# A change to a kernel

A Trainium2 kernel in raw Bass. Each change is traced through the code before it is run; then its result is given, and at the end why.

## The inputs

The reference program's inputs, by name, type and shape:

~~~text
x: float32 [8, 256, 512]
ctx_2048: float32 [8, 256, 512]
mask_Bx1x2048_bf1: bool [8, 1, 512]
L0_xattn_Wq: float32 [256, 256]
L0_xattn_bq: float32 [256]
L0_xattn_Wk: float32 [256, 256]
L0_xattn_bk: float32 [256]
L0_xattn_Wv: float32 [256, 256]
L0_xattn_bv: float32 [256]
L1_xattn_ln1_w: float32 [512]
L1_xattn_ln1_b: float32 [512]
L1_xattn_ln2_w: float32 [512]
L1_xattn_ln2_b: float32 [512]
L1_xattn_maa_x: float32 [512]
L1_xattn_maa_w1: float32 [512, 160]
L1_xattn_maa_w2: float32 [5, 32, 512]
L1_xattn_maa_stack: float32 [1, 5, 512]
L1_xattn_time_decay: float32 [512]
L1_xattn_td_w1: float32 [512, 64]
L1_xattn_td_w2: float32 [64, 512]
L1_xattn_u: float32 [32, 16, 1]
L1_xattn_Wr: float32 [512, 512]
L1_xattn_Wk: float32 [512, 512]
L1_xattn_Wv: float32 [512, 512]
L1_xattn_Wg: float32 [512, 512]
L1_xattn_Wo: float32 [512, 512]
L1_xattn_gn_w: float32 [512]
L1_xattn_gn_b: float32 [512]
L1_xattn_ffn_maa_k: float32 [512]
L1_xattn_ffn_maa_r: float32 [512]
L1_xattn_Wfk: float32 [512, 512]
L1_xattn_Wfr: float32 [512, 512]
L1_xattn_Wfv: float32 [512, 512]
L2_xattn_ln1_scale: float32 [512]
L2_xattn_ln1_offset: float32 [512]
L2_xattn_wq1: float32 [512, 2048]
L2_xattn_bq1: float32 [2048]
L2_xattn_wk1: float32 [512, 2048]
L2_xattn_bk1: float32 [2048]
L2_xattn_wv1: float32 [512, 2048]
L2_xattn_bv1: float32 [2048]
L2_xattn_wo1: float32 [2048, 512]
L2_xattn_bo1: float32 [512]
L2_xattn_bias_k1: float32 [1, 1, 16, 128]
L2_xattn_bias_v1: float32 [1, 1, 16, 128]
L2_xattn_ln2_scale: float32 [512]
L2_xattn_ln2_offset: float32 [512]
L2_xattn_wq2: float32 [512, 2048]
L2_xattn_bq2: float32 [2048]
L2_xattn_wk2: float32 [512, 2048]
L2_xattn_bk2: float32 [2048]
L2_xattn_wv2: float32 [512, 2048]
L2_xattn_bv2: float32 [2048]
L2_xattn_wo2: float32 [2048, 512]
L2_xattn_bo2: float32 [512]
L2_xattn_bias_k2: float32 [1, 1, 16, 128]
L2_xattn_bias_v2: float32 [1, 1, 16, 128]
L2_xattn_ln_mlp_scale: float32 [512]
L2_xattn_ln_mlp_offset: float32 [512]
L2_xattn_w_fc1: float32 [512, 2048]
L2_xattn_b_fc1: float32 [2048]
L2_xattn_w_fc2: float32 [2048, 512]
L2_xattn_b_fc2: float32 [512]
L3_xattn_theta_w: float32 [128, 256]
L3_xattn_theta_b: float32 [128]
L3_xattn_phi_w: float32 [128, 256]
L3_xattn_phi_b: float32 [128]
L3_xattn_g_w: float32 [128, 256]
L3_xattn_g_b: float32 [128]
L3_xattn_w_w: float32 [256, 128]
L3_xattn_w_b: float32 [256]
L3_xattn_bn_gamma: float32 [256]
L3_xattn_bn_beta: float32 [256]
L3_xattn_bn_mean: float32 [256]
L3_xattn_bn_var: float32 [256]
~~~

## The kernel

This version passes the check below. Parts that the changes do not touch are left out, as marked.

~~~python
from contextlib import ExitStack
import concourse.bass as bass
from concourse import mybir
B, L, E = 8, 256, 512
P = 128
EC = E // P
LC = L // P
LN_EPS = 1e-5
H0, D0 = 16, L // 16
G0 = 4
HG = H0 // G0
CG = HG * D0
# ... lines 13 to 24 left out
AHEAD = 128
# ... lines 26 to 28 left out
def layer0(nc, x, xT, ctx, mask_row, mask_col, wqk, qkb, aug, wv, bv, mask_sel, ident_in, x1T):
    with ExitStack() as stack:
        def sb(name, shape, dt=F32):
            return stack.enter_context(nc.sbuf_tensor("a_" + name, shape, dt))
        sems = []
        def sem(name):
            sems.append(nc.alloc_semaphore("a_" + name))
            return sems[-1]
        def dma_sem(name):
            return stack.enter_context(nc.semaphore("a_" + name))
# ... lines 39 to 62 left out
        XQ = sb("xq", [P, EC, L])
# ... lines 64 to 84 left out
        OUT = XQ
# ... lines 86 to 97 left out
        out_free, out_stored, passed, out_ready = sem("out_free"), dma_sem("out_stored"), sem("passed"), sem("out_ready")
# ... lines 99 to 104 left out
        def after(b, g, by=1):
# ... lines 106 to 253 left out
        def _(pe):
# ... lines 255 to 297 left out
            def maxima(b, g, m, bank=BM, waited=0):
# ... lines 299 to 304 left out
                for a in range(2):
                    rows = head_rows(p, a)
# ... lines 307 to 312 left out
            def scores(b, g, n):
# ... lines 314 to 321 left out
                for i, (keys, queries) in enumerate(((KH, QH), (KH, QL), (KL, QH))):
                    for a in range(2):
                        rows = head_rows(p, a)
# ... lines 325 to 430 left out
        def _(act):
            act.wait_ge(memset_done, 1 + AHEAD)
            def queries(b, g):
                it = b * G0 + g
                act.wait_ge(q_ps, it + 1 + AHEAD)
                act.activation(QH[:, g, :], ps[:, BX, :], ACT.Identity, bias=QKB[:, 0, g:g + 1]).then_inc(qh_ready, 1)
            def keys(b, g):
                it = b * G0 + g
                act.wait_ge(k_ps, it + 1 + AHEAD)
                act.activation(KH[:, g, :], ps[:, BX, :], ACT.Identity, bias=QKB[:, 1, g:g + 1]).then_inc(kh_ready, 1)
# ... lines 441 to 445 left out
            def cut_c(b):
                act.activation(CH[:, :, :], C[:, :, :], ACT.Copy).then_inc(xc_high, 1)
# ... lines 448 to 452 left out
            def take_pair(b, g, p):
# ... lines 454 to 456 left out
                act.activation(OT[:, p, :], ps[:, BO, :], ACT.Copy).then_inc(ot_ready, 1)
# ... lines 458 to 516 left out
        def _(dve):
            def mask_rows(b):
                dve.wait_ge(inputs_in, (b + 1) * N_IN + AHEAD)
                dve.wait_ge(k_ps, b * G0 + AHEAD)
                dve.tensor_scalar(MBRR[:, :], M8R[:, :], -NEG, NEG, ALU.mult, ALU.add).then_inc(mask_ready, 1)
# ... lines 522 to 535 left out
            def queries(b, g):
                it = b * G0 + g
                dve.wait_ge(qh_ready, it + 1 + AHEAD)
                dve.scalar_tensor_tensor(QL[:, g, :], ps[:, BX, :], QKB[:, 0, g:g + 1], QH[:, g, :], ALU.add, ALU.subtract).then_inc(ql_ready, 1)
            def keys(b, g):
                it = b * G0 + g
                dve.wait_ge(kh_ready, it + 1 + AHEAD)
                dve.scalar_tensor_tensor(KL[:, g, :], ps[:, BX, :], QKB[:, 1, g:g + 1], KH[:, g, :], ALU.add, ALU.subtract).then_inc(kl_ready, 1)
# ... lines 544 to 566 left out
            def take_values(b, half):
# ... lines 568 to 570 left out
                dve.tensor_tensor(VS[:, 2 * half:2 * half + 2, :], ps[:, BX, :].rearrange("p (c m) -> p c m", c=2),
                                  BVB[:, :].unsqueeze(1).broadcast_to([P, 2, L]), ALU.add).then_inc(vs_ready, 1)
            def mask_x(b):
                dve.wait_ge(stats_x_in, (b + 1) * N_STATS + AHEAD)
                dve.wait_ge(out_ready, b + AHEAD)
# ... lines 576 to 657 left out
(V_LN1W, V_LN1B, V_LN2W, V_LN2B, V_MAAX, V_STACK, V_TD, V_U, V_GNW, V_GNB, V_FK, V_FR) = \
# ... lines 659 to 661 left out
MIX_K, MIX_W, MIX_V, MIX_R, MIX_G = range(5)
MIXES = (MIX_K, MIX_R, MIX_W, MIX_V, MIX_G)
def layer1(nc, x1T, prevs, s0, vecs, w8, maa_w1, maa_w2, td_w1, td_w2, selv, selg, blk, bmc, bb, x2T):
    with ExitStack() as stack:
        def sb(name, shape, dt=F32):
            return stack.enter_context(nc.sbuf_tensor("b_" + name, shape, dt))
        sems = []
        def sem(name):
            sems.append(nc.alloc_semaphore("b_" + name))
            return sems[-1]
        def dma_sem(name):
            return stack.enter_context(nc.semaphore("b_" + name))
        QUADS = EC * 4
        STEPS = EC * S1
# ... lines 676 to 688 left out
        VEC = sb("vec", [P, NV1, EC])
# ... lines 690 to 694 left out
        XB = sb("xb", [P, EC, L])
        XCA = sb("xca", [P, EC, L])
        ZA = sb("za", [P, EC, L])
        XPA = sb("xpa", [P, EC, L + 1])
        SXA = sb("sxa", [P, EC, L])
        SDA = sb("sda", [P, L])
        XF = sb("xf", [P, 2, EC, L])
# ... lines 702 to 707 left out
        VX = sb("vx", [P, 2, 2, EC, L], F32R)
        GT = sb("gt", [P, 2, EC, L])
        OG = sb("og", [P, 2, EC, L])
        SB = sb("sb", [P, 3, 4, L + 1])
        SQB = sb("sqb", [P, EC, L])
        ZB = sb("zb", [P, EC, L])
        XPB = sb("xpb", [P, EC, L + 1])
        SXB = sb("sxb", [P, EC, L])
# ... lines 716 to 722 stand in the diff
        def half(bank, i):
            return ps[:, bank, (i % 2) * L:(i % 2 + 1) * L]
        def both(bank):
            return ps[:, bank, :].rearrange("p (c t) -> p c t", c=2)
        def spread_bank(quad, s):
            return SPREAD + 2 * (quad % 2) + s // 2
        consts_in, w1_in, pv_in, memset_done, sel_ready, bo_ready = [sem(n) for n in ("consts_in", "w1_in", "pv_in", "memset_done", "sel_ready", "bo_ready")]
# ... lines 730 to 749 stand in the diff
        def stages(b):
            return (b if 0 <= b < B else None), (b + 1 if b + 1 < B else None), (b - 1 if b >= 1 else None)
        def at(n, first, count, every=1):
            i, r = divmod(n - first, every)
            return i if r == 0 and 0 <= i < count else None
        def mix_at(n, lag):
            for e, first in enumerate(MIX_AT):
                for i in range(2):
                    if n == first + 2 * i + lag:
                        return e, i
            return None
        @block.sync
        def _(sp):
# ... lines 763 to 774 left out
            for t in range(1, B + 2):
                if t < B:
                    sp.wait_ge(a_xc, t + AHEAD)
                    sp.dma_start(XA[:, :, :], x1T[t]).then_inc(x_in, 16)
                    if t > 1:
                        sp.wait_ge(s_ready, (t - 1) * QUADS + AHEAD)
                        sp.wait_ge(first_in, (t - 1) * QUADS + AHEAD)
                    sp.dma_start(S0[:, t % 2], s0[t]).then_inc(s0_in[t % 2], 16)
                post = t - 2
                if post >= 0:
                    if post > 0:
                        sp.wait_ge(out_ready, post + AHEAD)
                        sp.dma_start(x2T[post - 1], OUT[:, :, :]).then_inc(out_stored, 16)
                    sp.dma_start(XB[:, :, :], x1T[post]).then_inc(res_in, 16)
            sp.wait_ge(out_ready, B + AHEAD)
            sp.dma_start(x2T[B - 1], OUT[:, :, :]).then_inc(out_stored, 16)
            sp.wait_ge(out_stored, B * 16 + AHEAD)
        @block.tensor
        def _(pe):
            pe.wait_ge(memset_done, 1 + AHEAD)
            def spread(b, q):
                quad = b * QUADS + q
                c, jq = divmod(q, 4)
                if q == 0:
                    pe.wait_ge(v_read, (b + 1) * 2 + AHEAD)
                    if b == 0:
                        pe.wait_ge(sel_ready, 1 + AHEAD)
                if quad >= 2:
                    pe.wait_ge(s_ready, quad - 1 + AHEAD)
                for i in range(2):
                    for a in range(2):
                        mm = pe.matmul(half(spread_bank(quad, 2 * a), i), SELV[:, 2 * jq + i, :], VX[:, b % 2, a, c, :], start=True, stop=True, skip_group_check=True)
                mm.then_inc(spread_ps, 1)
            def gather(b, q):
                quad = b * QUADS + q
# ... lines 810 to 817 left out
            def before_pa(u):
                if u >= 1:
                    pe.wait_ge(pa_read, u + AHEAD)
# ... lines 821 to 825 left out
            def pre_stage(t, n):
                if n == PA_MEAN:
                    pe.wait_ge(x_in, (t + 1) * 16 + AHEAD)
                    if t > 0:
                        pe.wait_ge(mix_read, t * 10 + AHEAD)
# ... lines 831 to 845 left out
                if n == PA_H1:
# ... lines 847 to 849 left out
                    mm.then_inc(h_ps, 1)
                if mix_at(n, 0):
                    e, i = mix_at(n, 0)
                    f = MIXES[e]
                    strip = slice(32 * (f % 4), 32 * (f % 4) + 32)
                    if e == 0 and i == 0:
                        pe.wait_ge(t_ready, t + 1 + AHEAD)
                    else:
                        pe.wait_ge(mix_read, t * 10 + e * 2 + i + AHEAD)
                    for o in range(2 * i, 2 * i + 2):
                        mm = pe.matmul(half(PF, o), W2[strip, f // 4, o * P:(o + 1) * P], T0[strip, :] if f < 4 else T1[:, :], start=True, stop=True,
                                       skip_group_check=True)
                    mm.then_inc(mix_ps, 1)
                for first, unit, e, w in ((AT_K, U_K, 0, W_K), (AT_R, U_R, 1, W_R), (AT_V, U_V, 3, W_V), (AT_G, U_G, 4, W_G)):
                    i = at(n, first, 2, 2)
                    if i is not None:
                        u = t * UNITS + unit + i
                        if i == 0:
                            pe.wait_ge(xf_ready, t * 5 + e + 1 + AHEAD)
# ... lines 869 to 878 stand in the diff
                    pe.wait_ge(xf_ready, t * 5 + 3 + AHEAD)
                    before_pa(u)
                    for k in range(EC):
                        mm = pe.matmul(half(PA, 0)[0:DD, :], TW1[:, k, :], XF[:, 0, k, :], start=(k == 0), stop=(k == EC - 1), skip_group_check=True)
                    mm.then_inc(pa_ps, 1)
                i = at(n, AT_TW2, 2)
                if i is not None:
                    u = t * UNITS + U_TW2 + i
                    before_pa(u)
                    for o in range(2 * i, 2 * i + 2):
                        mm = pe.matmul(half(PA, o), TW2[:, o * P:(o + 1) * P], TW[:, :], start=True, stop=True, skip_group_check=True)
                    mm.then_inc(pa_ps, 1)
                i = at(n, AT_BONUS, 2)
                if i is not None:
                    if i == 0:
                        pe.wait_ge(rk_ready, t + 1 + AHEAD)
# ... lines 895 to 899 left out
                    mm.then_inc(pa_ps, 1)
            def post_stage(s, n):
                i = at(n, AT_GM, 2, 2)
                if i is not None:
                    pe.wait_ge(og_ready, s * EC + 2 * i + 2 + AHEAD)
                    if i == 0:
                        pe.wait_ge(fv_read, s * 2 + AHEAD)
# ... lines 907 to 917 left out
                i = at(n, AT_BB, 2, 2)
                if i is not None:
# ... lines 920 to 923 left out
                    for c in range(2 * i, 2 * i + 2):
                        mm = pe.matmul(half(PB, c), BB[:, c, :], RS[:, :], start=True, stop=True, skip_group_check=True)
                    mm.then_inc(bb_ps, 1)
                i = at(n, AT_WO, 2, 2)
                if i is not None:
                    if i == 0:
                        pe.wait_ge(gated, s + 1 + AHEAD)
                        pe.wait_ge(gs_ready, s * 2 + 2 + AHEAD)
# ... lines 932 to 938 stand in the diff
                    for k in range(EC):
                        mm = pe.matmul(half(PB, 0), MEANW[:, :], XB[:, k, :], start=(k == 0), stop=(k == EC - 1), skip_group_check=True)
                    mm.then_inc(p_mean, 1)
                if n == AT_VAR:
                    pe.wait_ge(p_sq, s + 1 + AHEAD)
                    for k in range(EC):
                        mm = pe.matmul(half(PB, 1), MEANW[:, :], SQB[:, k, :], start=(k == 0), stop=(k == EC - 1), skip_group_check=True)
                    mm.then_inc(p_var, 1)
                i = at(n, AT_FK, 2, 2)
                if i is not None:
                    if i == 0:
                        pe.wait_ge(fk_in, s + 1 + AHEAD)
                        pe.wait_ge(p_sd, s + 1 + AHEAD)
# ... lines 952 to 955 left out
                    project(PB, W_FK, i, XK).then_inc(fk_ps, 1)
                i = at(n, AT_FR, 2, 2)
                if i is not None:
# ... lines 959 to 963 left out
                    else:
                        pe.wait_ge(tr_ready, s * 2 + 1 + AHEAD)
                    project(PB, W_FR, i, XR).then_inc(fr_ps, 1)
                i = at(n, AT_FV, 2, 2)
                if i is not None:
                    if i == 0:
                        pe.wait_ge(tr_ready, (s + 1) * 2 + AHEAD)
                        if s == 0:
                            pe.wait_ge(weights_in[W_FV], 16)
                    else:
                        pe.wait_ge(fv_read, s * 2 + 1 + AHEAD)
                    project(PB, W_FV, i, KK).then_inc(fv_ps, 1)
            for b in range(-1, B + 1):
                scan, pre, post = stages(b)
                for n in range(STEPS):
# ... lines 979 to 983 left out
                    if r == 2:
                        if scan is not None and q > 0:
                            gather(scan, q - 1)
                        if post is not None and q == 0:
                            gather(post, QUADS - 1)
                    if post is not None:
                        post_stage(post, n)
                    if pre is not None:
                        pre_stage(pre, n)
        @block.scalar
        def _(act):
            act.wait_ge(pv_in, 2 * 16 + AHEAD)
            act.wait_ge(memset_done, 1 + AHEAD)
            def pre_stage(t, n):
                if n == PA_MEAN + 2:
                    act.wait_ge(a_xc, t + 1 + AHEAD)
                    if t > 0:
                        act.wait_ge(pa_ps, (t - 1) * UNITS + U_BONUS + 2 + AHEAD)
                    act.activation(SQA[:, :, :], XCA[:, :, :], ACT.Square).then_inc(a_sq, 1)
                if n == PA_VAR + 1:
                    act.wait_ge(a_var, t + 1 + AHEAD)
                    act.activation(SDA[:, :], half(PF, 1), ACT.Sqrt, bias=EPS[:, 0:1]).then_inc(a_sd, 1)
                if n == PA_VAR + 5:
                    act.wait_ge(a_xn, t + 1 + AHEAD)
                    if t > 0:
                        act.wait_ge(xf_ready, t * 5 + AHEAD)
                    act.activation(XPA[:, :, 0:1], PV[:, t, :, 1:2], ACT.Copy)
                    for k in range(EC):
                        mm = act.activation(XPA[:, k, 1:L + 1], XCA[:, k, :], ACT.Identity, scale=VEC[:, V_LN1W, k:k + 1], bias=VEC[:, V_LN1B, k:k + 1])
                    act.drain().then_inc(a_xp, 1)
                if n == PA_H1 + 1:
                    act.wait_ge(h_ps, t + 1 + AHEAD)
# ... lines 1016 to 1021 stand in the diff
                        if t >= 2 and i == 0:
                            act.wait_ge(s_ready if unit == U_K else y_ready, (t - 1) * QUADS + AHEAD)
                        act.wait_ge(pa_ps, t * UNITS + unit + i + 1 + AHEAD)
                        act.activation(dst[:, t % 2, 2 * i:2 * i + 2, :], both(PA), ACT.Copy).then_inc(pa_read, 1)
                if n == AT_TW1:
                    act.wait_ge(pa_ps, t * UNITS + U_TW1 + 1 + AHEAD)
                    act.activation(TW[:, :], half(PA, 0)[0:DD, :], ACT.Tanh).then_inc(pa_read, 1)
                i = at(n, AT_TW2, 2)
                if i is not None:
                    if t >= 2 and i == 0:
                        act.wait_ge(s_ready, (t - 1) * QUADS + AHEAD)
                    act.wait_ge(pa_ps, t * UNITS + U_TW2 + i + 1 + AHEAD)
                    for o in range(2 * i, 2 * i + 2):
                        act.activation(WT[:, t % 2, o, :], half(PA, o), ACT.Exp, bias=VEC[:, V_TD, o:o + 1])
                    act.drain().then_inc(pa_read, 1)
                    if i == 1:
                        act.activation(WT[:, t % 2], WT[:, t % 2], ACT.Exp, scale=-1.0).then_inc(w_ready, 1)
                i = at(n, AT_BONUS, 2)
                if i is not None:
                    act.wait_ge(pa_ps, t * UNITS + U_BONUS + i + 1 + AHEAD)
                    act.activation(BON[:, 2 * i:2 * i + 2, :], both(PA), ACT.Copy).then_inc(pa_read, 1)
                i = at(n, AT_V, 2, 2)
                if i is not None:
# ... lines 1045 to 1050 stand in the diff
                    act.drain().then_inc(pa_read, 1)
                i = at(n, AT_G, 2, 2)
                if i is not None:
                    if i == 0:
                        act.wait_ge(v_read, (t + 1) * 2 + AHEAD)
                        if t >= 2:
                            act.wait_ge(gated, t - 1 + AHEAD)
                    act.wait_ge(pa_ps, t * UNITS + U_G + i + 1 + AHEAD)
                    act.activation(GT[:, t % 2, 2 * i:2 * i + 2, :], both(PA), ACT.Copy, scale=0.5)
                    act.activation(TH[:, 2 * i:2 * i + 2, :], both(PA), ACT.Tanh, scale=0.5)
                    act.drain().then_inc(pa_read, 1)
            def post_stage(s, n):
# ... lines 1063 to 1069 stand in the diff
                    if s > 0:
                        act.wait_ge(bb_ps, s * 2 + AHEAD)
                    act.activation(RS[:, :], half(PB, 0)[0:NH1, :], ACT.Sqrt, bias=EPS[0:NH1, 0:1]).then_inc(gd_ready, 1)
                if n == AT_BB + 4:
                    act.wait_ge(gs_ready, s * 2 + 2 + AHEAD)
# ... lines 1075 to 1080 stand in the diff
                    act.activation(SQB[:, :, :], OG[:, s % 2], ACT.Square).then_inc(p_sq, 1)
                if n == AT_VAR + 1:
                    act.wait_ge(p_var, s + 1 + AHEAD)
                    act.activation(SDB[:, :], half(PB, 1), ACT.Sqrt, bias=EPS[:, 0:1]).then_inc(p_sd, 1)
                if n == AT_VAR + 5:
                    act.wait_ge(p_xn, s + 1 + AHEAD)
                    if s > 0:
                        act.wait_ge(fv_ps, s * 2 + AHEAD)
                    act.activation(XPB[:, :, 0:1], PV[:, s, :, 0:1], ACT.Copy)
                    for k in range(EC):
                        act.activation(XPB[:, k, 1:L + 1], OG[:, s % 2, k, :], ACT.Identity, scale=VEC[:, V_LN2W, k:k + 1], bias=VEC[:, V_LN2B, k:k + 1])
                    act.drain().then_inc(p_xp, 1)
                i = at(n, AT_FK, 2, 2)
                if i is not None:
                    if i == 0:
                        act.wait_ge(fr_in, s + 1 + AHEAD)
                    act.wait_ge(fk_ps, s * 2 + i + 1 + AHEAD)
                    act.activation(KK[:, 2 * i:2 * i + 2, :], both(PB), ACT.Relu)
                    act.drain()
                    act.activation(KK[:, 2 * i:2 * i + 2, :], KK[:, 2 * i:2 * i + 2, :], ACT.Square).then_inc(kk_ready, 1)
                i = at(n, AT_FR, 2, 2)
# ... lines 1102 to 1107 stand in the diff
                if q == 0:
                    act.wait_ge(s0_in[b % 2], (b // 2 + 1) * 16 + AHEAD)
                if quad >= 3:
                    act.wait_ge(y_used, quad - 2 + AHEAD)
                act.activation(SB[:, quad % 3, :, 0:1], S0[:, b % 2, c, 4 * jq:4 * jq + 4].unsqueeze(2), ACT.Copy).then_inc(first_in, 1)
            for b in range(-1, B + 1):
                scan, pre, post = stages(b)
                for n in range(STEPS):
# ... lines 1116 to 1118 left out
                    if post is not None:
                        post_stage(post, n)
# ... lines 1121 to 1123 left out
        def _(pool):
            pool.memset(MEANW[:, :], 1.0 / E)
            pool.memset(EPS[:, :], LN_EPS).then_inc(memset_done, 1)
            def pre_stage(t, n):
                if n == PA_VAR + 3:
                    pool.wait_ge(a_rs, t + 1 + AHEAD)
                    pool.tensor_tensor(XCA[:, :, :], XCA[:, :, :], SDA[:, :].unsqueeze(1).broadcast_to([P, EC, L]), ALU.mult).then_inc(a_xn, 1)
# ... lines 1131 to 1151 stand in the diff
                    pool.wait_ge(gt_ready, s + 1 + AHEAD)
# ... lines 1153 to 1165 stand in the diff
                for n in range(STEPS):
                    if post is not None:
                        post_stage(post, n)
                    if pre is not None:
                        pre_stage(pre, n)
                    q, r = divmod(n, 4)
                    if scan is not None and r == 3:
                        quad = scan * QUADS + q
                        pool.wait_ge(s_ready, quad + 1 + AHEAD)
                        pool.wait_ge(first_in, quad + 1 + AHEAD)
                        pool.tensor_tensor(SB[:, quad % 3, :, 0:L], SB[:, quad % 3, :, 0:L],
                                           RT[:, scan % 2, q // 4, :].unsqueeze(1).broadcast_to([P, 4, L]), ALU.mult).then_inc(y_ready, 1)
        @block.vector
        def _(dve):
            dve.wait_ge(pv_in, 2 * 16 + AHEAD)
            def vec(v, o):
                return VEC[:, v, o:o + 1]
# ... lines 1183 to 1188 left out
            def multiply(b, q):
                quad = b * QUADS + q
                c, jq = divmod(q, 4)
                if q == 0:
                    dve.wait_ge(pa_read, b * UNITS + U_K + 2 + AHEAD)
                dve.wait_ge(spread_ps, quad + 1 + AHEAD)
                first = spread_bank(quad, 0)
                a = ps[:, first:first + 2, :].rearrange("p b (s t) -> p (b s) t", s=2)
                dve.tensor_tensor(a, KT[:, b % 2, c, :].unsqueeze(1).broadcast_to([P, 4, L]), a, ALU.mult).then_inc(a_ready, 1)
            def scan_step(b, n):
                q, r = divmod(n, 4)
                quad = b * QUADS + q
                c, jq = divmod(q, 4)
                if n == 0:
                    dve.wait_ge(w_ready, b + 1 + AHEAD)
# ... lines 1204 to 1206 left out
                    if quad >= 3:
                        dve.wait_ge(y_used, quad - 2 + AHEAD)
                mm = dve.tensor_tensor_scan(SB[:, quad % 3, r, 1:L + 1], WT[:, b % 2, c, :], half(spread_bank(quad, r), r), S0[:, b % 2, c, 4 * jq + r:4 * jq + r + 1],
                                            ALU.mult, ALU.add)
                if r == 3:
                    mm.then_inc(s_ready, 1)
            def take_sums(b, c):
                dve.wait_ge(y_used, b * QUADS + 4 * c + 4 + AHEAD)
                dve.wait_ge(v_read, b * 2 + c // 2 + 1 + AHEAD)
                dve.tensor_tensor(OG[:, b % 2, c, :], OG[:, b % 2, c, :], half(GATHER, c), ALU.add).then_inc(og_ready, 1)
            def pre_stage(t, n):
                if n == PA_MEAN + 1:
                    dve.wait_ge(a_mean, t + 1 + AHEAD)
                    if t > 0:
                        dve.wait_ge(gt_ready, t + AHEAD)
                    dve.tensor_tensor(XCA[:, :, :], XA[:, :, :], half(PF, 0).unsqueeze(1).broadcast_to([P, EC, L]), ALU.subtract).then_inc(a_xc, 1)
                if n == PA_VAR + 2:
                    dve.wait_ge(a_sd, t + 1 + AHEAD)
                    dve.reciprocal(SDA[:, :], SDA[:, :]).then_inc(a_rs, 1)
                if n == PA_H0 - 1:
                    dve.wait_ge(a_sx, t + 1 + AHEAD)
                    dve.wait_ge(a_var, t + 1 + AHEAD)
# ... lines 1229 to 1255 stand in the diff
                    dve.wait_ge(gm_ps, s * 2 + i + 1 + AHEAD)
                    dve.tensor_tensor(OG[:, s % 2, 2 * i:2 * i + 2, :], OG[:, s % 2, 2 * i:2 * i + 2, :],
                                      both(PB), ALU.subtract).then_inc(gc_ready, 1)
                if n == AT_GV + 3:
                    dve.wait_ge(gd_ready, s + 1 + AHEAD)
                    dve.reciprocal(RS[:, :], RS[:, :]).then_inc(gr_ready, 1)
                i = at(n, AT_BB + 1, 2, 2)
                if i is not None:
                    dve.wait_ge(bb_ps, s * 2 + i + 1 + AHEAD)
# ... lines 1265 to 1276 stand in the diff
                    dve.tensor_tensor(OG[:, s % 2], XB[:, :, :], half(PB, 0).unsqueeze(1).broadcast_to([P, EC, L]), ALU.subtract).then_inc(p_xc, 1)
                if n == AT_VAR + 2:
                    dve.wait_ge(p_sd, s + 1 + AHEAD)
                    dve.reciprocal(SDB[:, :], SDB[:, :]).then_inc(p_rs, 1)
                for first, dst, v, done in ((AT_FK - 2, XK, V_FK, fk_in), (AT_FK - 1, XR, V_FR, fr_in)):
                    if n == first:
                        dve.wait_ge(p_sx, s + 1 + AHEAD)
                        dve.wait_ge(wo_ps, (s + 1) * 2 + AHEAD)
                        dve.wait_ge(p_var, s + 1 + AHEAD)
# ... lines 1286 to 1302 stand in the diff
                    q, r = divmod(n, 4)
                    if scan is not None:
                        if n == 0:
                            multiply(scan, 0)
                        if r == 3 and q + 1 < QUADS:
                            multiply(scan, q + 1)
                        scan_step(scan, n)
                    if post is not None and n == 3:
                        take_sums(post, EC - 1)
                    if scan is not None and n > 4 and n % 16 == 3:
# ... lines 1313 to 1322 stand in the diff
W2 = EC * P
HSTEP = 4
PARTS = 12
(V2_NW, V2_NB, V2_BO) = range(3)
(C2_BQ, C2_BK, C2_KEY, C2_BV) = range(4)
def layer2(nc, x2T, ctxT, wq, wk, wv, heads, value_rows, part_mask, chunk_mask, downs, fc1, fc1_b, vec2, ident_in, x3T):
    with ExitStack() as stack:
        def sb(name, shape, dt=F32):
            return stack.enter_context(nc.sbuf_tensor("c_" + name, shape, dt))
        sems = []
        def sem(name):
            sems.append(nc.alloc_semaphore("c_" + name))
            return sems[-1]
        def dma_sem(name):
            return stack.enter_context(nc.semaphore("c_" + name))
# ... lines 1338 to 1346 left out
        VEC = sb("vec", [P, 3, 3, EC])
# ... lines 1348 to 1365 left out
        PB = sb("pb", [P, 3, 4])
# ... lines 1367 to 1386 left out
        S = {n: sem(n) for n in names.split()}
# ... lines 1388 to 1392 left out
        piece_in = [sem(f"piece_in{i}") for i in range(5)]
        piece_high = [sem(f"piece_high{i}") for i in range(5)]
        piece_cut = [sem(f"piece_cut{i}") for i in range(5)]
        rows_in = [sem(f"rows_in{i}") for i in range(2)]
# ... lines 1397 to 1425 left out
        def _(sp):
# ... lines 1427 to 1442 left out
            def pair(b, more):
# ... lines 1444 to 1477 left out
        def _(pool):
# ... lines 1479 to 1482 left out
            def cut(slot, count):
                pool.wait_ge(piece_high[slot], count + 1 + AHEAD)
                pool.sem_inc(passed, 1)
                pool.tensor_tensor(piece(WL, slot), piece(WR, slot), piece(WH, slot), ALU.subtract).then_inc(piece_cut[slot], 1)
            def norm_low(n):
                for k in range(EC):
                    pool.wait_ge(h_high, n * EC + k + 1 + AHEAD)
                    pool.sem_inc(passed, 1)
                    pool.tensor_tensor(HL[:, k, :], H[:, k, :], HH[:, k, :], ALU.subtract).then_inc(h_ready, 1)
# ... lines 1492 to 1521 left out
        def _(pe):
# ... lines 1523 to 1554 left out
            def values(b, a, j, half):
                pe.wait_ge(v_low, v_count(b, a, j) * 2 + half + AHEAD)
# ... lines 1557 to 1574 left out
            def turn(N):
# ... lines 1576 to 1584 left out
                pe.transpose(ps[0:PARTS, BS, 384:384 + P], PB[:, :, :].rearrange("p a i -> p (a i)"), ID[:, :]).then_inc(tb_ps, 1)
# ... lines 1586 to 1602 left out
            with pe.Fori(0, NPAIR) as b:
                with pe.Fori(0, 2) as a:
# ... lines 1605 to 1614 left out
                    def head(j, c, first=False):
                        u, v = c % 2, c // 2
                        N = (b * 2 + a) * H2 + j * 2 + u
# ... lines 1618 to 1662 left out
        def _(act):
            act.wait_ge(memset_done, 1 + AHEAD)
            def norm(n, middle=None):
# ... lines 1666 to 1671 left out
                act.activation(SD[:, :], ps[:, BK, :], ACT.Sqrt, bias=EPS[:, 0:1]).then_inc(sd_ready, 1)
                for k in range(EC):
                    act.wait_ge(h_full, n * EC + k + 1 + AHEAD)
                    act.activation(HH[:, k, :], H[:, k, :], ACT.Copy).then_inc(h_high, 1)
            def cut(slot, count):
                act.wait_ge(piece_in[slot], (count + 1) * 16 + AHEAD)
                act.activation(piece(WH, slot), piece(WR, slot), ACT.Copy).then_inc(piece_high[slot], 1)
            def queries(N, u):
                act.wait_ge(col_ready, N + 1 + AHEAD)
                act.wait_ge(q_ps, N + 1 + AHEAD)
                act.activation(QH[:, u, :], ps[:, BQ, :], ACT.Identity, bias=COL[:, u, C2_BQ:C2_BQ + 1]).then_inc(q_high, 1)
# ... lines 1683 to 1695 left out
            with act.Fori(0, NPAIR) as b:
                act.wait_ge(ct_in, (b + 1) * 32 + AHEAD)
                act.activation(CTH[:, :, :], CT, ACT.Copy).then_inc(ct_high, 1)
                with act.Fori(0, 2) as a:
# ... lines 1700 to 1712 left out
                    def head(j, c, first=False):
                        u, v = c % 2, c // 2
                        N = (b * 2 + a) * H2 + j * 2 + u
# ... lines 1716 to 1721 left out
                        if not first:
                            context(N - 1, 1 - u)
                            act.activation(G[:, j * 2 + u - 1, :], ps[:, BC, :], ACT.Identity, bias=COL[:, 1 - u, C2_BV:C2_BV + 1]).then_inc(c_ready, 1)
# ... lines 1725 to 1734 left out
                        for i in range(2):
                            act.wait_ge(t_ps, N * 2 + i + 1 + AHEAD)
                            act.wait_ge(c_ps, N + AHEAD)
                            act.activation(PTH[:, i, :, :], ps[:, BT + i, :].rearrange("p (t q) -> p t q", t=2), ACT.Copy).then_inc(pt_high, 1)
# ... lines 1739 to 1753 left out
                    def context_high(j, u):
                        act.wait_ge(g_used, b * 48 + a * 16 + j * 4 + u - 1 + AHEAD)
                        act.sem_inc(passed, 1)
                        act.activation(GH[:, u % 2, :], G[:, j * 4 + u, :], ACT.Copy).then_inc(g_high, 1)
                    head_steps(act, head)
                    context(N0 + H2 - 1, 1)
                    act.activation(G[:, H2 - 1, :], ps[:, BC, :], ACT.Identity, bias=COL[:, 1, C2_BV:C2_BV + 1]).then_inc(c_ready, 1)
# ... lines 1761 to 1768 left out
                with act.Fori(0, FC2 // 2) as f:
                    for u in range(2):
# ... lines 1771 to 1774 left out
                        act.activation(G[:, EC + u, :], ps[:, BQ + u, :], ACT.Gelu, bias=FB[:, f * 2 + u, :]).then_inc(gelu_ready, 1)
        @block.vector
        def _(dve):
            dve.wait_ge(consts_in, 6 * 16 + AHEAD)
            dve.wait_ge(memset_done, 1 + AHEAD)
            def norm(n, v, middle=None):
                dve.wait_ge(mean_ps, n + 1 + AHEAD)
                for k in range(EC):
                    dve.tensor_tensor(H[:, k, :], X[:, k, :], ps[:, BQ, :], ALU.subtract).then_inc(xc_ready, 1)
# ... lines 1784 to 1788 left out
                for k in range(EC):
                    dve.tensor_tensor(H[:, k, :], H[:, k, :], SD[:, :], ALU.mult)
                    dve.drain()
                    dve.tensor_scalar(H[:, k, :], H[:, k, :], VEC[:, v, V2_NW, k:k + 1], VEC[:, v, V2_NB, k:k + 1], ALU.mult, ALU.add).then_inc(h_full, 1)
# ... lines 1793 to 1799 left out
            def rows(N, count, u):
# ... lines 1801 to 1822 left out
            with dve.Fori(0, NPAIR) as b:
# ... lines 1824 to 1827 left out
                with dve.Fori(0, 2) as a:
# ... lines 1829 to 1834 left out
                    def head(j, c, first=False):
                        u, v = c % 2, c // 2
                        N = (b * 2 + a) * H2 + j * 2 + u
# ... lines 1838 to 1912 left out
def layer3(nc, x3T, ctx, theta_w, pg_w, pg_b, w_w, vec3, ident_in, out):
    with ExitStack() as stack:
        def sb(name, shape, dt=F32):
            return stack.enter_context(nc.sbuf_tensor("d_" + name, shape, dt))
        sems = []
        def sem(name):
            sems.append(stack.enter_context(nc.semaphore("d_" + name)))
            return sems[-1]
# ... lines 1921 to 1924 left out
        VEC = sb("vec", [P, NV3])
# ... lines 1926 to 1933 left out
        TH = sb("th", [P, E])
# ... lines 1935 to 1940 left out
        out_stored = stack.enter_context(nc.semaphore("d_out_stored"))
# ... lines 1942 to 2079 left out
def _l2(I):
# ... lines 2081 to 2085 left out
    rows=np.concatenate([np.stack([g('bias_v'+i).reshape(16,128),g('bv'+i).reshape(16,128)],1) for i in '12'])
# ... lines 2087 to 2120 left out
    I = {k: np.asarray(v) for k, v in inputs.items()}
# ... lines 2122 to 2131 left out
~~~

## The check

Each version is built for the chip and then run in the instruction-level simulator with its race detector on. The run must end, and the outputs must be finite and agree with the reference within bounds. A version can fail by a data race, a semaphore race, a deadlock, NaN or inf, wrong values, a read of memory that it has not written, or a refusal by the build. The simulator fills memory that was never written with NaN and refuses most reads of bytes that still belong to an earlier tile. The race detector takes semaphore waits and drains, with what follows from them, as order. Queue order serves between TensorE's matmuls and transposes, except in the row-tile case below; on another engine it does not order a compute instruction's write after an earlier compute instruction's read, whatever the distance. It also counts as data races, when nothing orders them, two engines on one PSUM bank and 32-partition quadrant, reads included; two matmuls from different row tiles of one tiling mode into one bank and quadrant; and two Pool instructions in which different Q7 cores both read or both write the same 16 partitions, the cores being counted from each operand's start partition. A wait on an engine's compute instruction covers its earlier compute instructions. Most reads of SBUF or PSUM bytes last written under another tensor's name are refused, padding included.

## Change 1, to the kernel above

~~~diff
--- before.py
+++ after.py
@@ -716,7 +716,7 @@
         SDB = sb("sdb", [P, L])
         RS = sb("rs", [NH1, L])
         SQA, TH, BON = ZA, XCA, XCA
-        XK, XR, KK, TR, OUT = ZB, SQB, XPB[:, :, 0:L], SXB, ZB
+        XK, XR, KK, TR, FV, OUT = ZB, SQB, XPB[:, :, 0:L], SXB, SQB, ZB
         SELF = ZB[:, :, :].rearrange("p a (b m) -> p (a b) m", m=P)
         ps = stack.enter_context(nc.psum_tensor("b_ps", [P, 8, 512], F32))
         SPREAD, GATHER, PF, PA, PB = 0, 4, 5, 6, 7
@@ -730,20 +730,20 @@
         weights_in = [dma_sem(f"weights_in{w}") for w in range(8)]
         x_in, s0_in, res_in = sem("x_in"), [sem(f"s0_in{i}") for i in range(2)], sem("res_in")
         a_mean, a_xc, a_sq, a_var, a_sd, a_rs, a_xn, a_xp, a_sx, a_z = [sem("a_" + n) for n in ("mean", "xc", "sq", "var", "sd", "rs", "xn", "xp", "sx", "z")]
-        h_ps, t_ready, mix_ps, mix_read, xf_ready = [sem(n) for n in ("h_ps", "t_ready", "mix_ps", "mix_read", "xf_ready")]
+        h_ps, t_ready, mix_ps, mix_read, xm_ready, xf_ready = [sem(n) for n in ("h_ps", "t_ready", "mix_ps", "mix_read", "xm_ready", "xf_ready")]
         pa_ps, pa_read, v_read, rk_ready, w_ready, gt_ready = [sem(n) for n in ("pa_ps", "pa_read", "v_read", "rk_ready", "w_ready", "gt_ready")]
         spread_ps, first_in, a_ready, s_ready, y_ready, y_used, og_ready = [sem(n) for n in ("spread_ps", "first_in", "a_ready", "s_ready", "y_ready", "y_used", "og_ready")]
         gm_ps, gc_ready, gq_ready, gv_ps, gd_ready, gr_ready, bb_ps, gs_ready, gn_ready, gated = \
             [sem(n) for n in ("gm_ps", "gc_ready", "gq_ready", "gv_ps", "gd_ready", "gr_ready", "bb_ps", "gs_ready", "gn_ready", "gated")]
-        wo_ps, x1_ready, p_mean, p_xc, p_sq, p_var, p_sd, p_rs, p_xn, p_xp, p_sx = \
-            [sem(n) for n in ("wo_ps", "x1_ready", "p_mean", "p_xc", "p_sq", "p_var", "p_sd", "p_rs", "p_xn", "p_xp", "p_sx")]
+        wo_ps, wo_read, x1_ready, p_mean, p_xc, p_sq, p_var, p_sd, p_rs, p_xn, p_xp, p_sx = \
+            [sem(n) for n in ("wo_ps", "wo_read", "x1_ready", "p_mean", "p_xc", "p_sq", "p_var", "p_sd", "p_rs", "p_xn", "p_xp", "p_sx")]
         fk_in, fr_in, fk_ps, kk_ready, fr_ps, tr_ready, fv_ps, fv_read, out_ready, out_stored = \
             [sem(n) for n in ("fk_in", "fr_in", "fk_ps", "kk_ready", "fr_ps", "tr_ready", "fv_ps", "fv_read", "out_ready", "out_stored")]
         U_K, U_R, U_TW1, U_TW2, U_BONUS, U_V, U_G, UNITS = 0, 2, 4, 5, 7, 9, 11, 13
         PA_MEAN, PA_VAR, PA_H0, PA_H1 = 1, 5, 16, 17
         MIX_AT = (19, 25, 30, 37, 44)
-        AT_K, AT_R, AT_TW1, AT_TW2, AT_BONUS, AT_V, AT_G = 26, 33, 38, 40, 43, 47, 55
-        AT_GM, AT_GV, AT_BB, AT_WO, AT_MEAN, AT_VAR, AT_FK, AT_FR, AT_FV = 4, 10, 14, 22, 28, 32, 43, 51, 59
+        AT_K, AT_R, AT_TW1, AT_TW2, AT_BONUS, AT_V, AT_G = 27, 33, 38, 40, 43, 47, 55
+        AT_GM, AT_GV, AT_BB, AT_WO, AT_MEAN, AT_VAR, AT_FK, AT_FR, AT_FV = 4, 10, 14, 22, 29, 33, 44, 51, 59
         stack.callback(nc.all_engine_barrier)
         stack.callback(lambda: nc.clear_and_free_semaphores(sems))
         block = stack.enter_context(nc.Block())
@@ -869,10 +869,6 @@
                             if t == 0:
                                 pe.wait_ge(weights_in[w], 16)
                         before_pa(u)
-                        if unit == U_G and i == 0:
-                            pe.wait_ge(v_read, (t + 1) * 2 + AHEAD)
-                        if unit == U_V and i == 1:
-                            pe.wait_ge(v_read, t * 2 + 1 + AHEAD)
                         project(PA, w, i, XF[:, e % 2]).then_inc(pa_ps, 1)
                 if n == AT_TW1:
                     u = t * UNITS + U_TW1
@@ -932,7 +928,7 @@
                         if s == 0:
                             pe.wait_ge(weights_in[W_O], 16)
                     else:
-                        pe.wait_ge(x1_ready, s * 2 + 1 + AHEAD)
+                        pe.wait_ge(wo_read, s * 2 + 1 + AHEAD)
                     project(PB, W_O, i, ZB).then_inc(wo_ps, 1)
                 if n == AT_MEAN:
                     pe.wait_ge(x1_ready, (s + 1) * 2 + AHEAD)
@@ -1016,6 +1012,14 @@
                     act.activation(T0[:, :], half(PF, 0), ACT.Tanh)
                     act.activation(T1[:, :], half(PF, 1)[0:DM, :], ACT.Tanh)
                     act.drain().then_inc(t_ready, 1)
+                if mix_at(n, 1):
+                    e, i = mix_at(n, 1)
+                    if i == 0 and (t > 0 or e >= 2):
+                        act.wait_ge(pa_ps, t * UNITS + (U_K, U_K, U_K + 2, U_R + 2, U_TW1 + 1)[e] + AHEAD)
+                    act.wait_ge(mix_ps, t * 10 + e * 2 + i + 1 + AHEAD)
+                    for o in range(2 * i, 2 * i + 2):
+                        act.activation(XF[:, e % 2, o, :], half(PF, o), ACT.Identity, bias=VEC[:, V_STACK + MIXES[e], o:o + 1])
+                    act.drain().then_inc(mix_read, 1)
                 for first, unit, dst in ((AT_K, U_K, KT), (AT_R, U_R, RT)):
                     i = at(n, first, 2, 2)
                     if i is not None:
@@ -1045,6 +1049,7 @@
                     if t >= 2 and i == 0:
                         act.wait_ge(spread_ps, (t - 1) * QUADS + AHEAD)
                     act.wait_ge(pa_ps, t * UNITS + U_V + i + 1 + AHEAD)
+                    act.activation(ZA[:, 2 * i:2 * i + 2, :], both(PA), ACT.Copy)
                     for a in range(2):
                         rows = slice(64 * a, 64 * a + 64)
                         act.activation(VX[rows, t % 2, a, 2 * i:2 * i + 2, :], both(PA)[rows], ACT.Copy)
@@ -1063,7 +1068,7 @@
                 if n == AT_GM + 4:
                     act.wait_ge(gc_ready, s * 2 + 2 + AHEAD)
                     if s > 0:
-                        act.wait_ge(fr_ps, s * 2 + AHEAD)
+                        act.wait_ge(out_ready, s + AHEAD)
                     act.activation(SQB[:, :, :], OG[:, s % 2], ACT.Square).then_inc(gq_ready, 1)
                 if n == AT_GV + 1:
                     act.wait_ge(gv_ps, s + 1 + AHEAD)
@@ -1075,6 +1080,12 @@
                     for c in range(EC):
                         act.activation(OG[:, s % 2, c, :], OG[:, s % 2, c, :], ACT.Identity, scale=VEC[:, V_GNW, c:c + 1], bias=VEC[:, V_GNB, c:c + 1])
                     act.drain().then_inc(gn_ready, 1)
+                i = at(n, AT_WO + 1, 2, 2)
+                if i is not None:
+                    if s > 0 and i == 0:
+                        act.wait_ge(out_ready, s + AHEAD)
+                    act.wait_ge(wo_ps, s * 2 + i + 1 + AHEAD)
+                    act.activation(SXB[:, 2 * i:2 * i + 2, :], both(PB), ACT.Copy).then_inc(wo_read, 1)
                 if n == AT_MEAN + 2:
                     act.wait_ge(p_xc, s + 1 + AHEAD)
                     act.wait_ge(gv_ps, s + 1 + AHEAD)
@@ -1102,6 +1113,10 @@
                 if i is not None:
                     act.wait_ge(fr_ps, s * 2 + i + 1 + AHEAD)
                     act.activation(TR[:, 2 * i:2 * i + 2, :], both(PB), ACT.Tanh, scale=0.5).then_inc(tr_ready, 1)
+                i = at(n, AT_FV + 1, 2, 2)
+                if i is not None:
+                    act.wait_ge(fv_ps, s * 2 + i + 1 + AHEAD)
+                    act.activation(FV[:, 2 * i:2 * i + 2, :], both(PB), ACT.Copy).then_inc(fv_read, 1)
             def states(b, q):
                 quad = b * QUADS + q
                 c, jq = divmod(q, 4)
@@ -1131,21 +1146,28 @@
                 if n == PA_VAR + 7:
                     pool.wait_ge(a_xp, t + 1 + AHEAD)
                     if t > 0:
-                        pool.wait_ge(mix_read, t * 10 + AHEAD)
+                        pool.wait_ge(xm_ready, t * 5 + AHEAD)
                     pool.tensor_tensor(SXA[:, :, :], XPA[:, :, 0:L], XPA[:, :, 1:L + 1], ALU.subtract).then_inc(a_sx, 1)
-                if mix_at(n, 2) and mix_at(n, 2)[1] == 1:
-                    e = mix_at(n, 2)[0]
-                    pool.wait_ge(mix_read, t * 10 + e * 2 + 2 + AHEAD)
+                if mix_at(n, 4) and mix_at(n, 4)[1] == 1:
+                    e = mix_at(n, 4)[0]
+                    pool.wait_ge(xm_ready, t * 5 + e + 1 + AHEAD)
                     pool.tensor_tensor(XF[:, e % 2], XF[:, e % 2], XPA[:, :, 1:L + 1], ALU.add).then_inc(xf_ready, 1)
                 if n == AT_R + 4:
                     pool.wait_ge(pa_read, t * UNITS + U_R + 2 + AHEAD)
                     pool.wait_ge(h_ps, t + 1 + AHEAD)
                     pool.tensor_tensor(ZA[:, :, :], RT[:, t % 2], KT[:, t % 2], ALU.mult).then_inc(rk_ready, 1)
-                if n == AT_G + 5:
-                    pool.wait_ge(pa_read, t * UNITS + U_G + 2 + AHEAD)
-                    pool.tensor_scalar(TH[:, :, :], TH[:, :, :], 1.0, None, ALU.add)
-                    pool.drain()
-                    pool.tensor_tensor(GT[:, t % 2], TH[:, :, :], GT[:, t % 2], ALU.mult).then_inc(gt_ready, 1)
+                i = at(n, AT_V + 2, 2, 2)
+                if i is not None:
+                    pair = slice(2 * i, 2 * i + 2)
+                    if t >= 2 and i == 0:
+                        pool.wait_ge(p_xp, t - 1 + AHEAD)
+                        pool.wait_ge(spread_ps, (t - 1) * QUADS + AHEAD)
+                    pool.wait_ge(pa_read, t * UNITS + U_V + i + 1 + AHEAD)
+                    for a in range(2):
+                        rows, other = slice(64 * a, 64 * a + 64), slice(64 - 64 * a, 128 - 64 * a)
+                        pool.tensor_tensor(VX[other, t % 2, a, pair, :], ZA[rows, pair, :], VX[rows, t % 2, a, pair, :], ALU.subtract)
+                    pool.tensor_tensor(OG[:, t % 2, pair, :], ZA[:, pair, :], BON[:, pair, :], ALU.mult)
+                    pool.drain().then_inc(v_read, 1)
             def post_stage(s, n):
                 if n == AT_BB + 6:
                     pool.wait_ge(gn_ready, s + 1 + AHEAD)
@@ -1153,13 +1175,19 @@
                     if s > 0:
                         pool.wait_ge(out_stored, s * 16 + AHEAD)
                     pool.tensor_tensor(ZB[:, :, :], OG[:, s % 2], GT[:, s % 2], ALU.mult).then_inc(gated, 1)
+                i = at(n, AT_WO + 3, 2, 2)
+                if i is not None:
+                    pair = slice(2 * i, 2 * i + 2)
+                    if i == 0:
+                        pool.wait_ge(res_in, (s + 1) * 16 + AHEAD)
+                    pool.wait_ge(wo_read, s * 2 + i + 1 + AHEAD)
+                    pool.tensor_tensor(XB[:, pair, :], XB[:, pair, :], SXB[:, pair, :], ALU.add).then_inc(x1_ready, 1)
                 if n == AT_VAR + 3:
                     pool.wait_ge(p_rs, s + 1 + AHEAD)
                     pool.tensor_tensor(OG[:, s % 2], OG[:, s % 2], SDB[:, :].unsqueeze(1).broadcast_to([P, EC, L]), ALU.mult).then_inc(p_xn, 1)
                 if n == AT_VAR + 7:
                     pool.wait_ge(p_xp, s + 1 + AHEAD)
-                    if s > 0:
-                        pool.wait_ge(fv_read, s * 2 + AHEAD)
+                    pool.wait_ge(x1_ready, (s + 1) * 2 + AHEAD)
                     pool.tensor_tensor(SXB[:, :, :], XPB[:, :, 0:L], XPB[:, :, 1:L + 1], ALU.subtract).then_inc(p_sx, 1)
             for b in range(-1, B + 1):
                 scan, pre, post = stages(b)
@@ -1229,27 +1257,13 @@
                     for o in range(EC):
                         dve.scalar_tensor_tensor(ZA[:, o, :], SXA[:, o, :], vec(V_MAAX, o), XPA[:, o, 1:L + 1], ALU.mult, ALU.add)
                     dve.drain().then_inc(a_z, 1)
-                if mix_at(n, 1):
-                    e, i = mix_at(n, 1)
-                    if i == 0:
-                        if t > 0 or e >= 2:
-                            dve.wait_ge(pa_ps, (t * UNITS + (U_K, U_K, U_K + 2, U_R + 2, U_TW1 + 1)[e]) + AHEAD)
-                    dve.wait_ge(mix_ps, t * 10 + e * 2 + i + 1 + AHEAD)
-                    for o in range(2 * i, 2 * i + 2):
-                        mm = dve.scalar_tensor_tensor(XF[:, e % 2, o, :], half(PF, o), vec(V_STACK + MIXES[e], o), SXA[:, o, :], ALU.add, ALU.mult)
-                    dve.drain().then_inc(mix_read, 1)
-                i = at(n, AT_V + 1, 2, 2)
-                if i is not None:
-                    pair = slice(2 * i, 2 * i + 2)
-                    if t >= 2 and i == 0:
-                        dve.wait_ge(p_xp, t - 1 + AHEAD)
-                        dve.wait_ge(spread_ps, (t - 1) * QUADS + AHEAD)
-                    dve.wait_ge(pa_read, t * UNITS + U_V + i + 1 + AHEAD)
-                    for a in range(2):
-                        rows, other = slice(64 * a, 64 * a + 64), slice(64 - 64 * a, 128 - 64 * a)
-                        dve.tensor_tensor(VX[other, t % 2, a, pair, :], both(PA)[rows], VX[rows, t % 2, a, pair, :], ALU.subtract)
-                    dve.tensor_tensor(OG[:, t % 2, pair, :], both(PA), BON[:, pair, :], ALU.mult)
-                    dve.drain().then_inc(v_read, 1)
+                if mix_at(n, 3) and mix_at(n, 3)[1] == 1:
+                    e = mix_at(n, 3)[0]
+                    dve.wait_ge(mix_read, t * 10 + e * 2 + 2 + AHEAD)
+                    dve.tensor_tensor(XF[:, e % 2], XF[:, e % 2], SXA[:, :, :], ALU.mult).then_inc(xm_ready, 1)
+                if n == AT_G + 7:
+                    dve.wait_ge(pa_read, t * UNITS + U_G + 2 + AHEAD)
+                    dve.scalar_tensor_tensor(GT[:, t % 2], TH[:, :, :], 1.0, GT[:, t % 2], ALU.add, ALU.mult).then_inc(gt_ready, 1)
             def post_stage(s, n):
                 i = at(n, AT_GM + 1, 2, 2)
                 if i is not None:
@@ -1265,12 +1279,6 @@
                     dve.wait_ge(gq_ready, s + 1 + AHEAD)
                     dve.tensor_tensor(OG[:, s % 2, 2 * i:2 * i + 2, :], OG[:, s % 2, 2 * i:2 * i + 2, :],
                                       both(PB), ALU.mult).then_inc(gs_ready, 1)
-                i = at(n, AT_WO + 1, 2, 2)
-                if i is not None:
-                    if i == 0:
-                        dve.wait_ge(res_in, (s + 1) * 16 + AHEAD)
-                    dve.wait_ge(wo_ps, s * 2 + i + 1 + AHEAD)
-                    dve.tensor_tensor(XB[:, 2 * i:2 * i + 2, :], XB[:, 2 * i:2 * i + 2, :], both(PB), ALU.add).then_inc(x1_ready, 1)
                 if n == AT_MEAN + 1:
                     dve.wait_ge(p_mean, s + 1 + AHEAD)
                     dve.wait_ge(gated, s + 1 + AHEAD)
@@ -1286,17 +1294,14 @@
                         for o in range(EC):
                             dve.scalar_tensor_tensor(dst[:, o, :], SXB[:, o, :], vec(v, o), XPB[:, o, 1:L + 1], ALU.mult, ALU.add)
                         dve.drain().then_inc(done, 1)
-                i = at(n, AT_FV + 1, 2, 2)
-                if i is not None:
-                    pair = slice(2 * i, 2 * i + 2)
-                    dve.wait_ge(fv_ps, s * 2 + i + 1 + AHEAD)
-                    if i == 0:
-                        dve.wait_ge(tr_ready, (s + 1) * 2 + AHEAD)
-                        dve.wait_ge(fk_ps, (s + 1) * 2 + AHEAD)
-                    dve.scalar_tensor_tensor(OUT[:, pair, :], TR[:, pair, :], 1.0, both(PB), ALU.add, ALU.mult).then_inc(fv_read, 1)
-                if n == STEPS - 1:
-                    dve.wait_ge(fv_read, (s + 1) * 2 + AHEAD)
-                    dve.scalar_tensor_tensor(OUT[:, :, :], OUT[:, :, :], 0.5, XB[:, :, :], ALU.mult, ALU.add).then_inc(out_ready, 1)
+            def finish(s):
+                dve.wait_ge(fv_read, (s + 1) * 2 + AHEAD)
+                dve.wait_ge(tr_ready, (s + 1) * 2 + AHEAD)
+                dve.wait_ge(fk_ps, (s + 1) * 2 + AHEAD)
+                dve.wait_ge(x1_ready, (s + 1) * 2 + AHEAD)
+                dve.scalar_tensor_tensor(OUT[:, :, :], TR[:, :, :], 1.0, FV[:, :, :], ALU.add, ALU.mult)
+                dve.drain()
+                dve.scalar_tensor_tensor(OUT[:, :, :], OUT[:, :, :], 0.5, XB[:, :, :], ALU.mult, ALU.add).then_inc(out_ready, 1)
             for b in range(-1, B + 1):
                 scan, pre, post = stages(b)
                 for n in range(STEPS):
@@ -1313,10 +1318,13 @@
                         take_sums(scan, n // 16 - 1)
                     if b == -1 and n == PA_VAR:
                         constants()
+                    if post is not None and post > 0 and n == 3:
+                        finish(post - 1)
                     if post is not None:
                         post_stage(post, n)
                     if pre is not None:
                         pre_stage(pre, n)
+            finish(B - 1)
 H2, K2, F2 = 16, 128, 2048
 N2 = 2 * L
 FC2 = F2 // P
~~~

### Trace

**Step 1. Hunks in order.**
1. New alias `FV` = `SQB`, which already carries `XR`.
2. New semaphores `xm_ready`, `wo_read`. `AT_K` 26→27, `AT_MEAN` 28→29, `AT_VAR` 32→33, `AT_FK` 43→44.
3. PE drops two `v_read` waits before `project(PA, ...)` for `U_G` and `U_V`.
4. PE second `W_O` projection waits on `wo_read` instead of `x1_ready`.
5. ACT evacuates `PF` into `XF` with a bias and increments `mix_read`.
6. ACT adds a copy of `both(PA)` into `ZA` at `AT_V`.
7. ACT waits on `out_ready` instead of `fr_ps` before writing `SQB`.
8. ACT copies `PB` into `SXB`, `wo_read`.
9. ACT copies `PB` into `FV`, `fv_read`.
10. Pool: waits move to `xm_ready`; the gate leaves Pool; the `VX` low part and the `OG` product arrive, reading `ZA`; `v_read` is now incremented here.
11. Pool adds `SXB` to `XB` (`x1_ready`); the `p_sx` write waits on `x1_ready`.
12. DVE loses the mix and V blocks, gains the `XF*SXA` product (`xm_ready`) and the gate (`gt_ready`).
13. DVE loses the `XB += PB` block.
14. DVE's output blocks become `finish(s)`.
15. `finish(post - 1)` at n == 3, and `finish(B - 1)` after the loop.

**Step 2. Is the new Pool subtract legal?** The line is `pool.tensor_tensor(VX[other, t % 2, a, pair, :], ZA[rows, pair, :], VX[rows, t % 2, a, pair, :], ALU.subtract)`. For a = 0, `rows` = 0:64 and `other` = 64:128. For a = 1, `rows` = 64:128 and `other` = 0:64. All operands are in SBUF, so the ban on PSUM for Pool is met. Both inputs start on the same partition. The Trainium skill, VectorE: DVE Perf Modes, says the compiler refuses `tensor_tensor` when the SBUF inputs' start partitions differ; that does not apply. The output is `F32R`, written by a compute instruction on Pool; the Trainium skill does not say whether that is refused. No printed line forces a refusal.

**Step 3. Q7 cores in that block.** Three Pool instructions stand with no wait between them; `pool.drain()` comes only after the third. The check counts cores from each operand's start partition, 16 partitions per core.
- Instruction A (a = 0): reads `ZA[0:64, pair]` and `VX[0:64, .., 0]` with cores 0 to 3, writes `VX[64:128, .., 0]` with cores 0 to 3.
- Instruction B (a = 1): reads `ZA[64:128, pair]`, start 64, so partitions 64–79 are core 0, 80–95 core 1, and so on. It writes `VX[0:64, .., 1]`.
- Instruction C: `pool.tensor_tensor(OG[:, t % 2, pair, :], ZA[:, pair, :], BON[:, pair, :], ALU.mult)` reads `ZA[0:128, pair]`, start 0, so partitions 64–79 are core 4, up to core 7 for 112–127.

A against B: A reads partitions 0–63 and writes 64–127; B reads 64–127 and writes 0–63. Both-read and both-write overlaps are absent, and the `VX` bytes differ in index `a`.
A against C: partitions 0–63 of `ZA` are read by cores 0–3 in both. No conflict.
B against C: partitions 64–79 of `ZA[:, pair]`, the very same bytes, are read by core 0 in B and by core 4 in C. No semaphore and no drain separates them. The Trainium skill, GPSIMD Engine Reference, states that consecutive Pool instructions are no barrier between cores: each core starts the next instruction when its own share is done. This is exactly the pattern the check counts as a data race. It first occurs at b = -1, pre = 0, n = `AT_V + 2` = 49, i = 0, and on every schedule.

**Step 4. Is anything met before n = 49 of t = 0?** Mix chain for e = 0 (`MIX_AT[0]` = 19): PE at n = 19, 21; ACT at 20, 22, `mix_read` reaches 2; DVE at lag 3, i = 1, n = 24, waits `mix_read` ≥ 2, `xm_ready` = 1; Pool at n = 25 waits `xm_ready` ≥ 1, `xf_ready` = 1; PE at `AT_K` = 27 waits `xf_ready` ≥ 1. PE's e = 1, i = 1 also sits at n = 27 and waits `mix_read` ≥ 3, given by ACT at n = 26, whose `pa_ps` wait is skipped for t = 0, e = 1. For e = 2, ACT at n = 31 waits `pa_ps` ≥ 2, given by PE at n = 27, 29; this also frees `XF[:, 0]`. For e = 3, ACT at 38 waits `pa_ps` ≥ 4 (PE 33, 35). For e = 4, ACT at 45 waits ≥ 5 (PE 38, needing `xf_ready` 3, Pool at 36). No cycle. DVE's read of `SXA` follows its own `a_sx` wait at n = 15.

**Step 5. `ZA` reuse by ACT (hunk 6).** `ZA` was written by Pool at n = 37 and read by the bonus matmuls after `rk_ready`. ACT at n = 47 waits `pa_ps` ≥ `U_V + 1` = 10, a later PE instruction, which covers those reads and through them the Pool write. The next write, `SQA` at t+1, waits `a_xc`, which DVE gives after `gt_ready` ≥ t+1, after `pa_read` for `U_G`, and ACT's G block waits `v_read` ≥ (t+1)·2. Pool's reads of `ZA` are thereby ordered.

**Step 6. Removed PE waits (hunk 3).** `PA` is now read only by ACT, and `before_pa(u)` waits `pa_read` ≥ u. ACT's `drain().then_inc(pa_read, 1)` covers the added copy. `TH` aliases `BON`; the `v_read` wait at `AT_G` protects it.

**Step 7. Post stage.** PE `W_O` at 22, 24; ACT at 23, 25; Pool at 25, 27; PE mean at 29 waits `x1_ready` ≥ (s+1)·2, which follows `wo_read`, so `PB` is free. `SXB` is `TR` of s−1, read in `finish(s-1)`; ACT waits `out_ready` ≥ s first. `FV` overwrites `XR`, read by the `W_FR` projections; ACT waits `fv_ps`, later on PE. `finish(post-1)` at n = 3 waits only on counts from the previous b, and ACT's `out_ready` wait at n = 8 comes after it. `finish` runs for 0..6 in the loop (post 1..7) and 7 afterwards: 8 increments, matching `sp.wait_ge(out_ready, B + AHEAD)`. SP loads `XB` for post after `out_ready` ≥ post, Pool needs it at n = 25: no cycle. `OUT` = `ZB` is written after `fk_ps`, which covers PE reads of `XK`; the earlier store is covered through `gated`. PE's first `PB` write waits `fv_read` ≥ 2s, now from ACT, the last reader.

**Step 8. Weighing.** The waits on the moved blocks close where printed, and no deadlock appears. The one fault the printed lines establish is Step 3: B and C read `ZA[64:128, pair]` with different Q7 cores and nothing between them, certain on the first pre stage. A build refusal of the partition-shifted `F32R` Pool write would come earlier, but no printed line shows it. The forecast is a data race at the first `AT_V + 2` block.

Verdict before the run: it fails with a data race (chance of passing: 6 in 100).

### Result

The version failed with a data race.

~~~text
RaceCondition: Serialization hazard (Pool instruction with Q7 core 0 reading SBUF partitions 64-79 then Pool instruction with Q7 core 4 reading SBUF partitions 64-79): the earlier instruction is Pool instruction #250 and engine Pool is only synchronized with Pool instructions through #248 when the current instruction issues; two Q7 cores both reading, or both writing, the same 16 SBUF partitions at the same time can corrupt data and hang the Pool engine (seen on trn2 hardware). Make the Pool engine wait for the earlier instruction's completion before it issues the current one.
Earlier instruction:
I-9207 :  PL TensorTensor out=[dt.float32r@b_vx_set+1024:[[4096, 64], [1, 512]]] in=[dt.float32@b_za_set+65536:[[1024, 64], [1, 512]], dt.float32r@b_vx_set+263168:[[4096, 64], [1, 512]]] op=AluOpType.subtract 
Current instruction:
I-9208 :  PL TensorTensor out=[dt.float32@b_og_set:[[2048, 128], [1, 512]]] in=[dt.float32@b_za_set:[[1024, 128], [1, 512]], dt.float32@b_xca_set:[[1024, 128], [1, 512]]] op=AluOpType.mult 
~~~

## Trying a fix

Step 3 names this fault: Pool #250 (I-9207) reads `ZA` partitions 64-79 through core 0, and I-9208 through core 4, synchronized only through #248. A drain must separate them; another before the subtracts mends the same slip against the n = 50 `XF` add.

~~~diff
--- before.py
+++ after.py
@@ -1164,7 +1164,9 @@
                         pool.wait_ge(spread_ps, (t - 1) * QUADS + AHEAD)
                     pool.wait_ge(pa_read, t * UNITS + U_V + i + 1 + AHEAD)
+                    pool.drain()
                     for a in range(2):
                         rows, other = slice(64 * a, 64 * a + 64), slice(64 - 64 * a, 128 - 64 * a)
                         pool.tensor_tensor(VX[other, t % 2, a, pair, :], ZA[rows, pair, :], VX[rows, t % 2, a, pair, :], ALU.subtract)
+                    pool.drain()
                     pool.tensor_tensor(OG[:, t % 2, pair, :], ZA[:, pair, :], BON[:, pair, :], ALU.mult)
                     pool.drain().then_inc(v_read, 1)
~~~

The inner drain ends both subtracts before the `OG` product changes the core mapping. The outer drain ends the `XF` add, and the `SB` product of n = 47, before the shifted subtracts; the existing last drain covers what follows. No count or space changes, and each drain waits only for issued Pool work, so no deadlock is added. A later hazard among the moved aliases or in left-out lines remains the main risk; the printed waits appear to close them. Chance of passing: 82 in 100.

The patched version passed the check.

The run bears out the drain before the `OG` product; it does not prove the one before the subtracts, which no run tested alone. The patched version was not run on a chip. The patch cures the fault and gives up the overlap of the subtracts with the Pool work on either side. "A drain must separate them" is too strong: a semaphore wait on the second subtract would also serve. The printed lines show no further place.

## Why change 1 failed

The check and the message give the rule: cores count from each operand's start partition, and two cores may not both read, or both write, the same 16 partitions without a wait or drain between. `pool.drain()` followed only the product. Before the change these lines ran on DVE, which has no Q7 cores.

The message reports that such a pair can corrupt data and hang the Pool engine, as seen on trn2.

The trace in hindsight. Step 3 decided it: B against C is the reported pair.

Step 3 is false in "A against C: ... No conflict." It compared reads only. A writes `VX` partitions 64-127 with cores 0-3, and C writes `OG` there with cores 4-7, with no wait between. The rule counts both-write pairs. Step 3 also looked only inside the block: the `XF` add at n = 50 reads and writes partitions 64-127 with cores 4-7, and no printed wait holds the subtracts of n = 51 behind it. Step 8's "one fault" is therefore false by that rule. No run reports these further pairs; the patched version puts a drain between the instructions of each.

The run reached the simulator, so the build accepted the shifted `F32R` Pool write doubted in steps 2 and 8. Step 5's `ZA` read by the bonus matmuls rested on left-out lines.

To carry over. When Pool instructions have operands that start at different partitions, within one instruction or from one to the next, number the Q7 cores from each operand's start partition. Compare reads with reads and writes with writes for every pair that no wait or drain separates, the Pool instructions before and after the block included.
